# A change to a kernel

A Trainium2 kernel in raw Bass. Each change is traced through the code before it is run; then its result is given, and at the end why.

## The inputs

The reference program's inputs, by name, type and shape:

~~~text
r_items: int32 [2048]
r_users: int32 [2048]
r_history_users: int32 [2048, 100]
L0_rec_item_table: float32 [12500, 128]
L0_rec_user_table: float32 [62500, 128]
L0_rec_W1: float32 [384, 1024]
L0_rec_b1: float32 [1024]
L0_rec_g1: float32 [1024]
L0_rec_be1: float32 [1024]
L0_rec_a1: float32 [1]
L0_rec_W2: float32 [1024, 512]
L0_rec_b2: float32 [512]
L0_rec_g2: float32 [512]
L0_rec_be2: float32 [512]
L0_rec_a2: float32 [1]
L0_rec_W3: float32 [512, 1]
L0_rec_b3: float32 [1]
~~~

## The kernel

This version passes the check below. Parts that the changes do not touch are left out, as marked.

~~~python
import itertools
from contextlib import ExitStack
import concourse.bass as bass
from concourse import mybir
P = 128
F32 = mybir.dt.float32
I32 = mybir.dt.int32
ALU = mybir.AluOpType
ACT = mybir.ActivationFunctionType
AX_X = mybir.AxisListType.X
GROUP = 4
GROUPS = 4
RING = GROUP * GROUPS
MIN_SLOTS = 20
FIRST_SLOTS = RING + 4 * GROUP
TOP = 8
END_SLOTS = GROUP - 1
OWN_SLOTS = 5
DICE_EPS = 0.001
BN_EPS = 1e-05
CHUNK = 256
FILLERS = (10, 8)
SIGNED = 6
def recommender_kernel(nc, items, users, history, item_table, user_table, W1, b1, g1, be1, a1,
                       W2, b2, g2, be2, a2, W3, b3, out):
    B, HIST = history.shape
    N_ITEM, D = item_table.shape
    N_USER = user_table.shape[0]
    D_IN, D1 = W1.shape
    D2 = W2.shape[1]
    TILES = B // P
    KX, M1, M2 = D_IN // P, D1 // P, D2 // P
    spans = [(0, P), (P, P)] + [(b, CHUNK) for b in range(CHUNK, B, CHUNK)]
    N_SPANS = len(spans)
    NARROW = 2
    DIRECT = 4
    QUARTER = 4 * P
    Z_DVE = 2
    FIRST = 2 * P
    Z_POOL = 1
    EARLY = 8
    LOW, HIGH = HIST // 2, HIST - MIN_SLOTS
    BINS = HIGH - LOW + 1
    LAST, LAST_ITEM = N_USER - 1, N_ITEM - 1
    SLOTS = TILES * HIST
    COLS = SLOTS + HIST + 2 * RING
    PAIRS = SLOTS // GROUP + TILES + 1
    assert D == P and D_IN == 3 * P and B % CHUNK == 0 and TILES * P == B
    assert CHUNK == 2 * P and N_USER % 2 == 0 and BINS * TILES <= 512 and 2 * TILES * TILES <= 512
    with ExitStack() as ctx:
        def sb(name, shape, dt=F32):
            return ctx.enter_context(nc.sbuf_tensor(name, shape, dt))
        def sem(name):
            return ctx.enter_context(nc.semaphore(name))
        h1 = sb("h1", [P, M1, B])
# ... lines 56 to 58 left out
        work = sb("work", [P, 3 * M1 * CHUNK])
        WHOSE, OUT = HIST, HIST + 2
        ROW = HIST + 4
        people = wide[:, 0:TILES * ROW].rearrange("p (t x) -> p t x", x=ROW)
        at = TILES * ROW
# ... lines 64 to 131 left out
        dev_sq = rows.rearrange("p j d -> p (j d)")
# ... lines 133 to 148 left out
        mean_of1 = sb("mean_of1", [P, P])
        ones = sb("ones", [P, P])
# ... lines 151 to 164 left out
        shift1 = sb("shift1", [P, M1])
        scale2 = sb("scale2", [P, M2])
        shift2 = sb("shift2", [P, M2])
        col_sum = sb("col_sum", [P, CHUNK])
        sq_sum = sb("sq_sum", [P, CHUNK])
        var_eps = sb("var_eps", [P, 1])
        end_live = sb("end_live", [P, END_SLOTS])
        end_score = sb("end_score", [P, END_SLOTS])
        bn_eps = sb("bn_eps", [P, 1])
        stats3 = sb("stats3", [P, TILES, 6])
        mv3 = sb("mv3", [P, TILES, 2])
        var2 = sb("var2", [P, TILES])
        inv2 = sb("inv2", [P, TILES])
# ... lines 178 to 184 left out
        b1c, g1c, be1c = (par[:, i * M1:(i + 1) * M1] for i in range(3))
        b2c, g2c, be2c, w3c = (par[:, 3 * M1 + i * M2:3 * M1 + (i + 1) * M2] for i in range(4))
        ps = ctx.enter_context(nc.psum_tensor("ps", [P, 8, 512], F32))
# ... lines 188 to 213 left out
        last_l1_ps = [ps[:, (2, 5, 3, 0)[m // 2], (m % 2) * P:(m % 2 + 1) * P] for m in range(M1)]
        def l1_of(t, m):
            return last_l1_ps[m] if t == TILES - 1 else l1_ps[:, m, :]
        avg_ps = [ps[:, 4 + 3 * i, 0:CHUNK] for i in range(2)]
        inv_ps = [ps[:, 5, i * CHUNK:(i + 1) * CHUNK] for i in range(2)]
        var_ps = ps[:, 6, 0:CHUNK]
        counted_ps = [ps[:, i, :] for i in range(3)]
        turned_ps = [ps[:, 3 + i, :] for i in range(2)]
        y_ps = ps[:, 0, 0:TILES]
        weighted_ps = [ps[:, i, :] for i in (5, 6, 7, 1, 2)]
        RING_W = 5
        ids_loaded = [sem(f"ids_loaded{i}") for i in range(2)]
        hist_loaded = [sem(f"hist_loaded{i}") for i in range(2)]
# ... lines 227 to 257 left out
        par_ready = sem("par_ready")
# ... lines 259 to 261 left out
        slot_no_made = sem("slot_no_made")
# ... lines 263 to 270 left out
        stream_over = sem("stream_over")
# ... lines 272 to 297 left out
        normed_other = sem("normed_other")
        normed_first = sem("normed_first")
        col_step = sem("col_step")
        col_summed = sem("col_summed")
        avg_ready = sem("avg_ready")
        dev_ready = sem("dev_ready")
        squared = sem("squared")
        first_squared = sem("first_squared")
        sq_step = sem("sq_step")
        sq_summed = sem("sq_summed")
        var_ready = sem("var_ready")
        rooted = sem("rooted")
        arg_ready = sem("arg_ready")
        gated = sem("gated")
        dice_done = sem("dice_done")
# ... lines 313 to 337 left out
        N_CONSTS = 16
        IDS_FIXED_1, IDS_FIXED_2 = 6, 14
        BINS_READ = 29
        N_FIRST, N_IDENT = 2, 4
        def hold(eng, semaphore, value):
            if not isinstance(value, int) or value > 0:
                eng.wait_ge(semaphore, value)
        def hold_apart(eng, semaphore, value):
            hold(eng, semaphore, value)
            if not isinstance(value, int):
                eng.sem_inc(passed, 1)
        def end_of(eng, t):
            return eng.value_load(ends[0:1, t + 1:t + 2], min_val=MIN_SLOTS * (t + 1), max_val=HIST * (t + 1))
        def more_of(eng, i):
            return eng.value_load(more[0:1, i:i + 1], min_val=1, max_val=TILES - OWN_SLOTS)
        def chunk(c):
            return slice(spans[c][0], spans[c][0] + spans[c][1])
        def tiles_of(c):
            return range(spans[c][0] // P, (spans[c][0] + spans[c][1]) // P)
        def dev_of(c):
            return dev[c % 3][:, 0:M1 * spans[c][1]]
        def by_block(flat, m):
            return flat.rearrange("p (m b) -> p m b", m=m)
        def stats_of(c):
            return () if c == 0 else (0, slice(0, CHUNK)) if c == 1 else (c - 1, chunk(c))
        def by_other(c):
            return range(3, M1) if c == 0 else range(0, M1) if c in (2, 4) else range(5, M1) if c == 3 else range(M1 - 2, M1)
        def z_before(q):
            return 0 if q == 0 else 2 * (M2 - Z_DVE) if q == 1 else 2 * (M2 - Z_DVE) + M2 - Z_POOL + (q - 2) * M2
        def others(c):
            return sum(len(by_other(x)) for x in range(1, c + 1))
        block = ctx.enter_context(nc.Block())
        @block.sync
        def _(sp):
            for i, of in enumerate((users, items)):
                sp.dma_start(ids_raw[:, i * TILES:(i + 1) * TILES], of.rearrange("(p t) -> p t", t=TILES)).then_inc(ids_loaded[i], 16)
            for i in range(2):
                half = slice(i * M1, (i + 1) * M1)
                sp.dma_start(hist_raw.rearrange("p (t h) -> p t h", h=HIST)[:, half, :],
                             history.rearrange("(p t) h -> p t h", t=TILES)[:, half, :]).then_inc(hist_loaded[i], 16)
            sp.dma_start(last_row[:, :], user_table[LAST:LAST + 1, :].to_broadcast([P, D])).then_inc(last_loaded, 16)
            sp.dma_start(last_item[:, :], item_table[LAST_ITEM:LAST_ITEM + 1, :].to_broadcast([P, D])).then_inc(last_loaded, 16)
# ... lines 380 to 393 left out
        def _(pool):
# ... lines 395 to 403 left out
            nc.gpsimd.memset(edge_no[:, :], N_USER / 2 - LAST + 0.5).then_inc(consts_made, 1)
            nc.gpsimd.memset(ones[:, :], 1.0).then_inc(consts_made, 1)
            nc.gpsimd.iota(bin_no[:, :], [[1, BINS]], base=LOW, channel_multiplier=0,
                           allow_small_or_imprecise_dtypes=True).then_inc(consts_made, 1)
# ... lines 408 to 418 left out
            nc.gpsimd.affine_select(out=not_after[:, :, :], in_=not_after[:, :, :], compare_op=ALU.is_ge, fill=0.0,
                                    base=0, pattern=[[1, TILES], [-1, TILES]], channel_multiplier=0).then_inc(consts_made, 1)
            nc.gpsimd.memset(mean_of1[:, :], 1.0 / D1).then_inc(slot_no_made, 1)
            nc.gpsimd.memset(var_eps[:, :], D1 * DICE_EPS).then_inc(slot_no_made, 1)
            nc.gpsimd.memset(bn_eps[:, :], BN_EPS).then_inc(slot_no_made, 1)
            nc.gpsimd.iota(slot_no, [[1, COLS]], base=0, channel_multiplier=0,
                           allow_small_or_imprecise_dtypes=True).then_inc(slot_no_made, 1)
            def set_flags(i):
                pool.wait_ge(prep, (IDS_FIXED_1, IDS_FIXED_2)[i])
                nc.gpsimd.tensor_scalar(people[:, :, OUT + i], ids_fix[:, i * TILES:(i + 1) * TILES], float((LAST, LAST_ITEM)[i]), None,
                                        ALU.is_equal).then_inc(flags_set, 1)
            def gather_own(i, of, idx):
                nc.gpsimd.indirect_dma_start(of, None, (user_table, item_table)[i],
                                             bass.IndirectOffsetOnAxis(idx, 0)).then_inc(own_landed[i], 16)
# ... lines 433 to 444 left out
            def gather(q, j):
                s = q * GROUP + j
                nc.gpsimd.indirect_dma_start(rows[:, s, :], None, user_table,
                                             bass.IndirectOffsetOnAxis(slot_idx[:, s:s + 1], 0)).then_inc(landed[s], 16)
            def relay(q, count):
                for j in range(GROUP):
                    pool.wait_ge(landed[q * GROUP + j], count)
                    pool.sem_inc(arrived, 1)
# ... lines 453 to 475 left out
            def normalise(c):
                for k in by_other(c):
                    nc.gpsimd.tensor_scalar(h1[:, k, chunk(c)], h1[:, k, chunk(c)], scale1[:, k:k + 1],
                                            shift1[:, k:k + 1], ALU.mult, ALU.add).then_inc(normed_other, 1)
# ... lines 480 to 531 left out
        def _(dve):
# ... lines 533 to 607 left out
            def find_places(t, j, of=slice(0, M1)):
                shape = [P, of.stop - of.start, P]
                nc.vector.scalar_tensor_tensor(places[:, of, j, :],
                                               rank.rearrange("p (m j) -> p m j", j=2)[:, of, j].unsqueeze(2).to_broadcast(shape),
                                               -float(t * P), col_no[:, 0:P].unsqueeze(1).to_broadcast(shape),
                                               ALU.add, ALU.is_equal).then_inc(places_found, 1)
            def find_own_places(i, t):
                shape = [P, OWN_SLOTS, P]
                nc.vector.scalar_tensor_tensor(own_places[i], own_rank[:, i, 0:OWN_SLOTS].unsqueeze(2).to_broadcast(shape),
                                               -float(t * P), col_no[:, 0:P].unsqueeze(1).to_broadcast(shape),
                                               ALU.add, ALU.is_equal).then_inc(own_places_found[i], 1)
                with dve.Fori(0, own_more[i]) as s:
                    hold(dve, more_used[i], own_more[i] * t + s + 1)
                    nc.vector.scalar_tensor_tensor(more_places[i][:, :], own_rank[:, i, bass.ds(s + OWN_SLOTS, 1)].to_broadcast([P, P]),
                                                   -float(t * P), col_no[:, 0:P],
                                                   ALU.add, ALU.is_equal).then_inc(more_found[i], 1)
# ... lines 624 to 634 left out
            def find_top(t, before):
                hold_apart(dve, keys_cut, before)
                nc.vector.max(top[:, :], ranked[:, t % 2, 0:HIST]).then_inc(top_found, 1)
            def hand_top(col, before):
                hold(dve, top_found, before + 1)
                nc.vector.tensor_scalar(stream[:, bass.ds(col, TOP)], top[:, :], -1.0, float(LAST), ALU.mult, ALU.add).then_inc(sorted_out, 1)
            def cut_top(t, before):
                hold_apart(dve, sorted_out, before + 1)
                of = ranked[:, t % 2, 0:HIST]
                nc.vector.match_replace(of, top[:, :], of, 0.0).then_inc(keys_cut, 1)
# ... lines 645 to 674 left out
            def slots_of(t):
                return dve.value_load(tile_slots[0:1, t:t + 1], min_val=MIN_SLOTS, max_val=HIST)
            def rounds_of(slots):
                return (slots + (TOP - 1)) >> 3
# ... lines 679 to 699 left out
            def layer1_stats(t):
                dve.wait_ge(l1_kept, M1 * (t + 1))
                for m in range(M1):
                    nc.vector.bn_stats(stats1[:, m, t, :], h1[:, m, t * P:(t + 1) * P]).then_inc(stats_done, 1)
            def weigh(g, t, op, bound, feed=False, round_no=None):
                hold(dve, arrived, g * GROUP + GROUP)
                at = bass.ds((g & (GROUPS - 1)) * GROUP, GROUP)
                pair = bass.ds(g * GROUP + t * GROUP, GROUP)
                nc.vector.tensor_tensor(prod[:, :, :], rows[:, at, :], user_now.unsqueeze(1).to_broadcast([P, GROUP, D]),
                                        ALU.mult).then_inc(multiplied, 1)
                if round_no is not None:
                    col = (round_no * TOP + begin[t + 1]).with_bounds(max_val=COLS - TOP)
                    find_top(t + 1, sorted_before[t] + round_no)
                hold(dve, multiplied, g + (t + 1))
                nc.vector.tensor_reduce(raw[:, pair], prod[:, :, :], AX_X, ALU.add).then_inc(dotted, 1)
                if round_no is not None:
                    hand_top(col, sorted_before[t] + round_no)
                hold(dve, dotted, g + (t + 1))
                nc.vector.scalar_tensor_tensor(score[:, pair], slot_no[:, bass.ds(g * GROUP, GROUP)], bound, raw[:, pair],
                                               op, ALU.mult).then_inc(scored, 1)
                if round_no is not None:
                    cut_top(t + 1, sorted_before[t] + round_no)
                if feed:
                    nc.vector.tensor_copy(slot_idx[:, at], stream[:, bass.ds(g * GROUP + RING, GROUP)]).then_inc(idx_ready, 1)
            next_slots = slots_of(1)
            def weigh_end(g, t, bound):
                nc.vector.tensor_scalar(end_live[:, :], slot_no[:, bass.ds(g * GROUP, END_SLOTS)], bound, None,
                                        ALU.is_lt).then_inc(end_marked, 1)
                dve.wait_ge(end_marked, 1)
                for j in range(END_SLOTS):
                    hold_apart(dve, arrived, g * GROUP + (j + 1))
                    nc.vector.scalar_tensor_tensor(prod[:, j, :], rows[:, bass.ds((g & (GROUPS - 1)) * GROUP + j, 1), :].squeeze(1),
                                                   end_live[:, j:j + 1], user_now, ALU.mult, ALU.mult,
                                                   accum_out=end_score[:, j:j + 1]).then_inc(end_scored, 1)
            sorted_before = [first_rounds]
            for t in range(TILES):
# ... lines 736 to 768 left out
                def group(r):
                    if isinstance(r, int) and not t:
                        return r
                    return (dve.snap(r + g0) if t else r).with_bounds(max_val=HIST * (t + 1) // GROUP - 1)
                from_begin = ends_f[:, t:t + 1]
                if last:
# ... lines 775 to 782 left out
                    dve.wait_ge(bn_step[0], M1)
                    nc.vector.memset(stats1[:, :, t - 2, 3], float((TILES - 2) * P)).then_inc(bn_step[0], 1)
                    nc.vector.tensor_tensor(stats1[:, :, t - 2, 4], mv[:, :, 0], b1c, ALU.subtract).then_inc(bn_step[0], 1)
                    nc.vector.tensor_scalar(stats1[:, :, t - 2, 5], mv[:, :, 1], float((TILES - 2) * P), None, ALU.mult).then_inc(bn_step[0], 1)
                    means = stats1[:, :, t - 1, :].rearrange("p m (h s) -> p m h s", s=3)[:, :, :, 1]
                    nc.vector.tensor_tensor(means, means, b1c.unsqueeze(2).to_broadcast([P, M1, 2]), ALU.subtract).then_inc(bn_step[0], 1)
                    with dve.Fori(GROUPS, g1 - g0) as r:
                        weigh(group(r), t, ALU.is_ge, from_begin, True)
                elif t == 0:
                    rounds = rounds_of(next_slots)
                    sorted_before.append(sorted_before[t] + rounds)
                    for i in range(2):
                        weigh(group(i), t, ALU.is_ge, from_begin, True)
# ... lines 796 to 848 left out
            dve.wait_ge(bn_step[0], n + 4)
            nc.vector.tensor_tensor(shift1[:, :], be1c, bn_m[:, :], ALU.subtract).then_inc(bn_ready[0], 1)
            dve.wait_ge(l1_kept, M1 * TILES)
            dve.wait_ge(bn_ready[0], 1)
            for k in by_other(0):
                nc.vector.tensor_scalar(h1[:, k, chunk(0)], h1[:, k, chunk(0)], scale1[:, k:k + 1],
                                        shift1[:, k:k + 1], ALU.mult, ALU.add).then_inc(normed_first, 1)
            def center(c):
                w = spans[c][1]
                dve.wait_ge(avg_ready, c + 1)
                if c >= 3:
                    dve.wait_ge(dice_done, 2 * (c - 2))
                nc.vector.tensor_tensor(by_block(dev_of(c), M1), h1[:, :, chunk(c)],
                                        avg_ps[c % 2][:, 0:w].unsqueeze(1).to_broadcast([P, M1, w]),
                                        ALU.subtract).then_inc(dev_ready, 1)
            def halve_squares(c, first):
                w = spans[c][1]
                sq = by_block(dev_sq[:, 0:M1 * w], M1)
                if first:
                    dve.wait_ge(squared, c)
                    nc.vector.tensor_tensor(sq[:, 0:4, :], sq[:, 0:4, :], sq[:, 4:8, :], ALU.add).then_inc(sq_step, 1)
                else:
                    dve.wait_ge(sq_step, 2 * c - 1)
                    nc.vector.tensor_tensor(sq[:, 0:2, :], sq[:, 0:2, :], sq[:, 2:4, :], ALU.add).then_inc(sq_step, 1)
                    dve.wait_ge(sq_step, 2 * c)
                    dve.wait_ge(var_ready, c)
                    nc.vector.tensor_tensor(sq_sum[:, 0:w], sq[:, 0, :], sq[:, 1, :], ALU.add).then_inc(sq_summed, 1)
            def halve_blocks(c, first):
                w = spans[c][1]
                half = by_block(col_tree[:, 0:4 * w], 4)
                if first:
                    dve.wait_ge(normed_act, sum(M1 - len(by_other(x)) for x in range(c + 1)))
                    dve.wait_ge(normed_other, others(c))
                    if c > DIRECT:
                        dve.wait_ge(col_summed, c - DIRECT)
                    nc.vector.tensor_tensor(half, h1[:, 0:4, chunk(c)], h1[:, 4:8, chunk(c)], ALU.add).then_inc(col_step, 1)
                else:
                    dve.wait_ge(col_step, 2 * (c - DIRECT) + 1)
                    nc.vector.tensor_tensor(half[:, 0:2, :], half[:, 0:2, :], half[:, 2:4, :], ALU.add).then_inc(col_step, 1)
                    dve.wait_ge(col_step, 2 * (c - DIRECT) + 2)
                    if c > DIRECT:
                        dve.wait_ge(avg_ready, c)
                    nc.vector.tensor_tensor(col_sum[:, 0:w], half[:, 0, :], half[:, 1, :], ALU.add).then_inc(col_summed, 1)
            def scale(c):
                w = spans[c][1]
                dve.wait_ge(rooted, c + 1)
                m = M1 if c else M1 // 2
                for k in range(0, M1, m):
                    of = by_block(dev_of(c), M1)[:, k:k + m, :]
                    nc.vector.tensor_tensor(of, of, inv_ps[c % 2][:, 0:w].unsqueeze(1).to_broadcast([P, m, w]),
                                            ALU.mult).then_inc(arg_ready, 1)
            def mix(c):
                if c == 0:
                    dve.wait_ge(par_ready, 6)
                for half in (slice(0, 4), slice(4, M1)):
                    dve.wait_ge(gated, c + 2 if c else half.stop // 4)
                    nc.vector.scalar_tensor_tensor(h1[:, half, chunk(c)], by_block(dev_of(c), M1)[:, half, :], over[:, 0:1],
                                                   h1[:, half, chunk(c)], ALU.add, ALU.mult).then_inc(dice_done, 1)
            def count_chunk(c):
                at, users_at = stats_of(c)
                dve.wait_ge(l2_kept, M2 * (c + 1))
                for k in range(M2):
                    nc.vector.bn_stats(stats2[:, k, at, :], h2[:, k, users_at]).then_inc(l2_stats_done, 1)
            center(0)
            center(1)
            scale(0)
            halve_squares(1, True)
            halve_squares(1, False)
            mix(0)
            center(2)
            scale(1)
            halve_squares(2, True)
            halve_squares(2, False)
            mix(1)
            scale(2)
            center(3)
            mix(2)
            for c in range(3, N_SPANS):
                halve_squares(c, True)
                if c + 1 < N_SPANS:
# ... lines 929 to 948 left out
            dve.wait_ge(bn_step[1], M2 + 2)
            nc.vector.tensor_tensor(shift2[:, :], be2c, bn_m[:, 0:M2], ALU.subtract).then_inc(bn_ready[1], 1)
            dve.wait_ge(bn_ready[1], 1)
            for users_at, k in itertools.product((slice(0, FIRST), slice(FIRST, QUARTER)), range(Z_DVE)):
                of = h2[:, k, users_at]
                nc.vector.tensor_scalar(of, of, scale2[:, k:k + 1], shift2[:, k:k + 1], ALU.mult, ALU.add).then_inc(z_first, 1)
            def count(t):
                dve.wait_ge(z_for_count, t + 1)
                nc.vector.bn_stats(stats3[:, t, :], counted_ps[t % 3]).then_inc(z_counted, 1)
            def aggregate(t):
                dve.wait_ge(z_counted, t + 1)
                nc.vector.bn_aggr(mv3[:, t, :], stats3[:, t, :]).then_inc(bn_step[1], 1)
            def spread(of):
                dve.wait_ge(bn_step[1], M2 + 2 + of.stop)
                nc.vector.tensor_scalar(var2[:, of], mv3[:, of, 1], float(D2), D2 * DICE_EPS,
                                        ALU.mult, ALU.add).then_inc(var2_ready, 1)
            def make_args(of):
                nc.vector.scalar_tensor_tensor(minus_arg[:, of], mv3[:, of, 0], -1.0, inv2[:, of],
                                               ALU.mult, ALU.mult).then_inc(arg2_ready, 1)
            def sum_up(t):
                dve.wait_ge(gated2, t + 1)
                dve.wait_ge(z_weighted, t + 1)
                nc.vector.scalar_tensor_tensor(gate[:, t, :], gate[:, t, :], over[:, 1:2], weighted_ps[t % RING_W],
                                               ALU.add, ALU.mult, accum_out=y_sum[:, t:t + 1]).then_inc(y_summed, 1)
# ... lines 973 to 997 left out
        def _(act):
# ... lines 999 to 1021 left out
            def keep_rows(t):
                act.wait_ge(rows_placed, t + 1)
                if t >= 2:
                    act.wait_ge(user_kept, t - 1)
                    act.wait_ge(item_set, t - 1)
                nc.scalar.activation(ranked[:, t % 2, :], rows_ps, ACT.Copy).then_inc(tile_kept, 1)
                nc.scalar.activation(whose[:, t, :], rows_ps[:, WHOSE:WHOSE + 2], ACT.Copy).then_inc(whose_kept, 1)
# ... lines 1029 to 1037 left out
            def keep_layer1(t, first):
                if t < TILES - 1:
                    act.wait_ge(l1_done, 2 * t + first // 4 + 1)
                for m in range(first, first + 4):
                    if t == TILES - 1 and m % 2 == 0:
                        act.wait_ge(stats_done, M1 * t + m + 2)
                    nc.scalar.activation(h1[:, m, t * P:(t + 1) * P], l1_of(t, m), ACT.Identity,
                                         bias=b1c[:, m:m + 1]).then_inc(l1_kept, 1)
# ... lines 1046 to 1075 left out
            for t in range(TILES):
# ... lines 1077 to 1081 left out
                nc.scalar.activation(last_scaled[:, :], last_row[:, :], ACT.Copy,
                                     scale=last_weight[:, 0:1]).then_inc(last_ready, 1)
                for i in range(GROUPS):
                    scale_rows(g0 + i, t)
# ... lines 1086 to 1101 left out
                if t == 0:
                    act.wait_ge(par_ready, 2)
                act.wait_ge(pooled, t + 1)
                if t < TILES - 1:
# ... lines 1106 to 1110 left out
            act.wait_ge(aggregated, M1)
            act.wait_ge(slot_no_made, 4)
            nc.scalar.activation(bn_r[:, :], mv_end[:, :, 1], ACT.Abs_reciprocal_sqrt, bias=bn_eps[:, 0:1]).then_inc(bn_rooted[0], 1)
            act.wait_ge(bn_ready[0], 1)
            def normalise(c):
                for k in range(M1):
                    if k not in by_other(c):
                        nc.scalar.activation(h1[:, k, chunk(c)], h1[:, k, chunk(c)], ACT.Identity,
                                             bias=shift1[:, k:k + 1], scale=scale1[:, k:k + 1]).then_inc(normed_act, 1)
            def take_root(c):
                w = spans[c][1]
                act.wait_ge(var_ready, c + 1)
                if c >= 2:
                    act.wait_ge(arg_ready, c)
                nc.scalar.activation(inv_ps[c % 2][:, 0:w], var_ps[:, 0:w], ACT.Abs_reciprocal_sqrt,
                                     bias=var_eps[:, 0:1]).then_inc(rooted, 1)
            def square(c):
                if c > 1:
                    act.wait_ge(sq_summed, c - 1)
                elif c:
                    act.wait_ge(var_ready, 1)
                else:
                    act.wait_ge(stream_over, 1)
                act.wait_ge(dev_ready, c + 1)
                n = M1 * spans[c][1]
                if c:
                    nc.scalar.activation(dev_sq[:, 0:n], dev_of(c), ACT.Square).then_inc(squared, 1)
                else:
                    for half in (slice(0, n // 2), slice(n // 2, n)):
                        nc.scalar.activation(dev_sq[:, half], dev_of(c)[:, half], ACT.Square).then_inc(first_squared, 1)
            def open_gate(c):
                n = M1 * spans[c][1] // (1 if c else 2)
                for k in range(1 if c else 2):
                    act.wait_ge(arg_ready, c + 2 if c else k + 1)
                    of = dev_of(c)[:, k * n:(k + 1) * n]
                    nc.scalar.activation(of, of, ACT.Sigmoid).then_inc(gated, 1)
            def keep_layer2(c):
                w = spans[c][1]
                for k in range(M2):
                    act.wait_ge(l2_done, 2 * c + k // 2 + 1)
                    nc.scalar.activation(h2[:, k, chunk(c)], l2_ps[c % 2][:, k, 0:w], ACT.Identity,
                                         bias=b2c[:, k:k + 1], scale=rest[:, 0:1]).then_inc(l2_kept, 1)
            normalise(0)
            normalise(1)
            square(0)
            normalise(3)
            take_root(0)
            square(1)
            open_gate(0)
            take_root(1)
            square(2)
            open_gate(1)
            take_root(2)
            keep_layer2(0)
            open_gate(2)
            for c in range(3, N_SPANS):
                square(c)
                keep_layer2(c - 2)
                take_root(c)
                if c + 2 < N_SPANS:
# ... lines 1171 to 1174 left out
            act.wait_ge(bn_step[1], M2)
            nc.scalar.activation(bn_r[:, 0:M2], mv[:, 0:M2, 1], ACT.Abs_reciprocal_sqrt, bias=bn_eps[:, 0:1]).then_inc(bn_rooted[1], 1)
            act.wait_ge(bn_ready[1], 1)
            def normalise_z(k, of):
                nc.scalar.activation(h2[:, k, of], h2[:, k, of], ACT.Identity, bias=shift2[:, k:k + 1],
                                     scale=scale2[:, k:k + 1]).then_inc(z_normed, 1)
            for k in range(Z_DVE, M2):
                normalise_z(k, slice(0, FIRST))
# ... lines 1183 to 1187 left out
            act.wait_ge(var2_ready, 1)
            nc.scalar.activation(inv2[:, 0:EARLY], var2[:, 0:EARLY], ACT.Abs_reciprocal_sqrt).then_inc(rooted2, 1)
            for t in range(TILES):
                if t == 0 or t == EARLY:
                    act.wait_ge(arg2_ready, 1 if t == 0 else 2)
                act.wait_ge(z_turned, t + 1)
                nc.scalar.activation(gate[:, t, :], turned_ps[t % 2], ACT.Sigmoid, bias=minus_arg[:, t:t + 1],
                                     scale=inv2[:, t:t + 1]).then_inc(gated2, 1)
        @block.tensor
        def _(pe):
            pe.wait_ge(consts_made, N_IDENT)
            pe.wait_ge(slots_counted, 2)
            for i in range(2):
                upto = ids_upto[:, (i + 1) * TILES - 1:(i + 1) * TILES]
                mm = nc.tensor.transpose(most_ps[:, i, :], upto, ident[:, :])
            mm.then_inc(most_turned, 1)
            pe.wait_ge(consts_made, N_CONSTS)
            def warm_up(count):
                for _ in range(count):
                    nc.tensor.matmul(filler_ps, ident[:, :], not_before[:, :], start=True, stop=True)
            pe.wait_ge(hist_fixed, 2)
            warm_up(FILLERS[0])
            pe.wait_ge(bins_counted, 1)
            nc.tensor.matmul(bins_ps, ones[:, :], bin_rows[:, :], start=True, stop=True).then_inc(bins_summed, 1)
            nc.tensor.matmul(before_ps, not_before[:, :], bin_rows[:, :], start=True, stop=True).then_inc(bins_summed, 1)
            pe.wait_ge(prep, BINS_READ)
            warm_up(FILLERS[1])
            def place_keys(t, j):
                if t:
                    pe.wait_ge(places_found, 2 * t + 3 + j)
                if j == 0 and t:
                    pe.wait_ge(tile_kept, t)
                    pe.wait_ge(whose_kept, t)
                for m in range(M1):
                    if t == 0 and m % 4 == 0:
                        pe.wait_ge(places_found, 2 * j + m // 4 + 1)
                    mm = nc.tensor.matmul(rows_ps, places[:, m, j, :], people[:, 2 * m + j, :],
                                          start=(j == 0 and m == 0), stop=(j == 1 and m == M1 - 1), skip_group_check=True)
                if j == 1:
                    mm.then_inc(rows_placed, 1)
# ... lines 1228 to 1235 left out
                def first(s):
                    return nc.tensor.matmul(of, own_places[i][:, s, :], own_rows[i][:, s, :], start=(i == 0 and s == 0),
                                            stop=(i == 1 and s == OWN_SLOTS - 1), skip_group_check=True)
# ... lines 1239 to 1261 left out
            def keep_busy(count):
                for _ in range(count):
                    nc.tensor.matmul(idle_ps, ident[:, :], ident[:, :], start=True, stop=True)
            def layer1_own(t, blocks):
                if blocks.start == 0:
                    pe.wait_ge(both_kept, t + 1)
                if t:
                    pe.wait_ge(l1_kept, M1 * (t - 1) + blocks.stop)
                for m in blocks:
                    for k, of in ((0, P), (2, 0)):
                        nc.tensor.matmul(l1_of(t, m), w1[:, k, m * P:(m + 1) * P], both_T[:, of:of + P],
                                         start=(k == 0 and (m == blocks.start or t == TILES - 1 and m % 2 == 0)), stop=False, skip_group_check=True)
            def layer1_pooled(t):
                if t == TILES - 1:
                    pe.wait_ge(pooled_kept, t + 1)
                else:
                    pe.wait_ge(both_kept, t + 2)
                for m in range(M1):
                    mm = nc.tensor.matmul(l1_of(t, m), w1[:, 1, m * P:(m + 1) * P],
                                          pooled_T[:, :] if t == TILES - 1 else both_T[:, 2 * P:3 * P],
                                          start=False, stop=True, skip_group_check=True)
                    if m % 4 == 3 or (t == TILES - 1 and m % 2):
                        mm.then_inc(l1_done, 1)
            def add_rows(g, t, first=False):
                if not isinstance(g, int):
                    g = pe.snap(g).with_bounds(max_val=HIST * (t + 1) // GROUP - 1)
                at = (g & (GROUPS - 1)) * (GROUP * D)
                if not isinstance(g, int) and t < TILES - 1:
                    at = pe.snap(at)
                hold(pe, rows_free, g + 1)
                if t == TILES - 1:
                    for j in range(GROUP):
                        mm = nc.tensor.matmul(pooled_ps, end_rows[:, j, :], ident[:, :], start=(first and j == 0), stop=False,
                                              skip_group_check=True)
                else:
                    mm = nc.tensor.matmul(ps[:, 1, :], ident[:, :], scaled[:, bass.ds(at, GROUP * D)], start=first, stop=False,
                                          skip_group_check=True)
                mm.then_inc(pair_summed, 1)
            def add_end(t):
                if t == TILES - 1:
                    for j in range(END_SLOTS):
                        pe.wait_ge(slot_scaled, j + 1)
                        mm = nc.tensor.matmul(pooled_ps, end_rows[:, j, :], ident[:, :], start=False, stop=False,
                                              skip_group_check=True)
                else:
                    pe.wait_ge(end_scaled, t + 1)
                    mm = nc.tensor.matmul(quarter_ps, ident[:, :], end_rows[:, :, :], start=False, stop=False,
                                          skip_group_check=True)
                mm.then_inc(pooled, 1)
            for t in range(TILES):
                begin.append(end_of(pe, t))
# ... lines 1313 to 1342 left out
                add_rows(g0 + 2, t)
                layer1_own(t, range(0, 4))
                add_rows(g0 + 3, t)
                if t == 0:
                    place_keys(2, 0)
                layer1_own(t, range(4, M1))
                with pe.Fori(g0 + GROUPS, g1) as g:
                    add_rows(g, t)
                if t + 2 < TILES:
                    place_keys(t + 2, 1)
                if t == TILES - 1:
                    keep_busy(3)
                add_end(t)
# ... lines 1356 to 1358 left out
            pe.wait_ge(w2_loaded, 16)
            pe.wait_ge(slot_no_made, 4)
            pe.wait_ge(l1_kept, M1 * TILES)
            def product(c, o):
                w = spans[c][1]
                if o == 0 and c >= 2:
                    pe.wait_ge(l2_kept, M2 * (c - 1))
                for k in range(M1):
                    if o == 0 and k % 4 == 0:
                        pe.wait_ge(dice_done, 2 * c + k // 4 + 1)
                    mm = nc.tensor.matmul(l2_ps[c % 2][:, o, 0:w], w2[:, k, o * P:(o + 1) * P], h1[:, k, chunk(c)],
                                          start=(k == 0), stop=(k == M1 - 1))
                if o % 2:
                    mm.then_inc(l2_done, 1)
            def average(c, blocks):
                w = spans[c][1]
                if c >= 2:
                    pe.wait_ge(dev_ready, c - 1)
                for k in blocks:
                    if k in by_other(c):
                        pe.wait_ge(normed_other if c else normed_first, (others(c - 1) if c else 0) + k - by_other(c).start + 1)
                    else:
                        pe.wait_ge(normed_act, sum(M1 - len(by_other(x)) for x in range(c)) + k + 1)
                    mm = nc.tensor.matmul(avg_ps[c % 2][:, 0:w], mean_of1[:, :], h1[:, k, chunk(c)],
                                          start=(k == 0), stop=(k == M1 - 1))
                if blocks.stop == M1:
                    mm.then_inc(avg_ready, 1)
            def average_sum(c):
                pe.wait_ge(dev_ready, c - 1)
                pe.wait_ge(col_summed, c - DIRECT + 1)
                nc.tensor.matmul(avg_ps[c % 2][:, 0:spans[c][1]], mean_of1[:, :], col_sum[:, 0:spans[c][1]],
                                 start=True, stop=True).then_inc(avg_ready, 1)
            def variance(c):
                w = spans[c][1]
                if c:
                    pe.wait_ge(rooted, c)
                    pe.wait_ge(sq_summed, c)
                    mm = nc.tensor.matmul(var_ps[:, 0:w], ones[:, :], sq_sum[:, 0:w], start=True, stop=True)
                else:
                    for k in range(M1):
                        if k % 4 == 0:
                            pe.wait_ge(first_squared, k // 4 + 1)
                        mm = nc.tensor.matmul(var_ps[:, 0:w], ones[:, :], dev_sq[:, k * w:(k + 1) * w],
                                              start=(k == 0), stop=(k == M1 - 1))
                mm.then_inc(var_ready, 1)
            average(0, range(M1))
            average(1, range(M1))
            variance(0)
            average(2, range(M1))
            average(3, range(M1))
            variance(1)
            for o in range(M2):
                product(0, o)
            variance(2)
            for o in range(M2):
                product(1, o)
            for c in range(2, N_SPANS):
                product(c, 0)
                if c + 1 < N_SPANS:
                    variance(c + 1)
                product(c, 1)
                if c + 2 < N_SPANS:
# ... lines 1421 to 1423 left out
            def turn_to_count(t):
# ... lines 1425 to 1436 left out
                for k in range(M2):
                    mm = nc.tensor.transpose(counted_ps[t % 3][:, k * P:(k + 1) * P], h2[:, k, t * P:(t + 1) * P], ident[:, :])
                mm.then_inc(z_for_count, 1)
            def turn(t):
                if t >= 2:
                    pe.wait_ge(gated2, t - 1)
                for k in range(M2):
                    mm = nc.tensor.transpose(turned_ps[t % 2][:, k * P:(k + 1) * P], h2[:, k, t * P:(t + 1) * P], ident[:, :])
                mm.then_inc(z_turned, 1)
            def turn_weighted(t):
                pe.wait_ge(zw_pool, M2 * (t * P // QUARTER + 1))
                if t >= RING_W:
                    pe.wait_ge(y_summed, t - RING_W + 1)
                elif t >= 3:
                    pe.wait_ge(z_counted, max(u for u in range(TILES) if u % 3 == t - 2) + 1)
                for k in range(M2):
                    mm = nc.tensor.transpose(weighted_ps[t % RING_W][:, k * P:(k + 1) * P], zw[:, k, t * P:(t + 1) * P], ident[:, :])
                mm.then_inc(z_weighted, 1)
            def move_home(t):
                if t < TILES - 1:
                    pe.wait_ge(y_moved, t + 1)
                else:
                    pe.wait_ge(last_moved, 1)
                mm = nc.tensor.matmul(y_ps, back[:, t, :], y_placed[:, t, :], start=(t == 0), stop=(t == TILES - 1),
                                      skip_group_check=True)
                if t == TILES - 1:
                    mm.then_inc(y_home, 1)
            pe.wait_ge(l2_kept, M2 * (N_SPANS - 1))
            for _ in range(18):
# ... lines 1466 to 1484 left out
_INS = ['r_items', 'r_users', 'r_history_users', 'L0_rec_item_table', 'L0_rec_user_table', 'L0_rec_W1', 'L0_rec_b1',
        'L0_rec_g1', 'L0_rec_be1', 'L0_rec_a1', 'L0_rec_W2', 'L0_rec_b2', 'L0_rec_g2', 'L0_rec_be2', 'L0_rec_a2',
        'L0_rec_W3', 'L0_rec_b3']
_OUTS = [((2048, 1), 'float32')]
def kernel(**inputs):
# ... lines 1490 to 1495 left out
    for name in _INS:
        a = _np.ascontiguousarray(inputs[name])
        arrays[f"in_{name}_dram"] = a
        args.append(nc.dram_tensor(f"in_{name}_dram", a.shape, _mybir.dt.from_np(a.dtype), kind="ExternalInput").ap())
    for i, (shape, dtype) in enumerate(_OUTS):
        dt = _mybir.dt.from_np(_np.dtype(dtype))
        args.append(nc.dram_tensor(f"out_{i}_dram", shape, dt, kind="ExternalOutput").ap())
# ... lines 1503 to 1507 left out
~~~

## The check

Each version is built for the chip and then run in the instruction-level simulator with its race detector on. The run must end, and the outputs must be finite and agree with the reference within bounds. A version can fail by a data race, a semaphore race, a deadlock, NaN or inf, wrong values, a read of memory that it has not written, or a refusal by the build. The simulator fills memory that was never written with NaN and refuses most reads of bytes that still belong to an earlier tile. The race detector takes semaphore waits and drains, with what follows from them, as order. Queue order serves between TensorE's matmuls and transposes, except in the row-tile case below; on another engine it does not order a compute instruction's write after an earlier compute instruction's read, whatever the distance. It also counts as data races, when nothing orders them, two engines on one PSUM bank and 32-partition quadrant, reads included; two matmuls from different row tiles of one tiling mode into one bank and quadrant; and two Pool instructions in which different Q7 cores both read or both write the same 16 partitions, the cores being counted from each operand's start partition. A wait on an engine's compute instruction covers its earlier compute instructions. Most reads of SBUF or PSUM bytes last written under another tensor's name are refused, padding included.

## Change 1, to the kernel above

~~~diff
--- before.py
+++ after.py
@@ -33,7 +33,8 @@
     spans = [(0, P), (P, P)] + [(b, CHUNK) for b in range(CHUNK, B, CHUNK)]
     N_SPANS = len(spans)
     NARROW = 2
-    DIRECT = 4
+    DIRECT = 3
+    ROOT_D1 = 32.0
     QUARTER = 4 * P
     Z_DVE = 2
     FIRST = 2 * P
@@ -45,7 +46,7 @@
     SLOTS = TILES * HIST
     COLS = SLOTS + HIST + 2 * RING
     PAIRS = SLOTS // GROUP + TILES + 1
-    assert D == P and D_IN == 3 * P and B % CHUNK == 0 and TILES * P == B
+    assert ROOT_D1 * ROOT_D1 == D1 and D == P and D_IN == 3 * P and B % CHUNK == 0 and TILES * P == B
     assert CHUNK == 2 * P and N_USER % 2 == 0 and BINS * TILES <= 512 and 2 * TILES * TILES <= 512
     with ExitStack() as ctx:
         def sb(name, shape, dt=F32):
@@ -168,6 +169,9 @@
         col_sum = sb("col_sum", [P, CHUNK])
         sq_sum = sb("sq_sum", [P, CHUNK])
         var_eps = sb("var_eps", [P, 1])
+        pivot = sb("pivot", [P, 3])
+        mean_sq = sb("mean_sq", [P, 2, P])
+        var_sum = sb("var_sum", [P, 2, P])
         end_live = sb("end_live", [P, END_SLOTS])
         end_score = sb("end_score", [P, END_SLOTS])
         bn_eps = sb("bn_eps", [P, 1])
@@ -217,6 +221,8 @@
         avg_ps = [ps[:, 4 + 3 * i, 0:CHUNK] for i in range(2)]
         inv_ps = [ps[:, 5, i * CHUNK:(i + 1) * CHUNK] for i in range(2)]
         var_ps = ps[:, 6, 0:CHUNK]
+        sq_ps = [ps[:, 6 - 3 * c, 0:P] for c in range(2)]
+        pivot_ps = ps[:, 6, 2 * P:2 * P + M1]
         counted_ps = [ps[:, i, :] for i in range(3)]
         turned_ps = [ps[:, 3 + i, :] for i in range(2)]
         y_ps = ps[:, 0, 0:TILES]
@@ -303,6 +309,11 @@
         dev_ready = sem("dev_ready")
         squared = sem("squared")
         first_squared = sem("first_squared")
+        squares_summed = sem("squares_summed")
+        mean_squared = sem("mean_squared")
+        var_found = sem("var_found")
+        pivot_summed = sem("pivot_summed")
+        pivot_step = sem("pivot_step")
         sq_step = sem("sq_step")
         sq_summed = sem("sq_summed")
         var_ready = sem("var_ready")
@@ -361,7 +372,7 @@
         def stats_of(c):
             return () if c == 0 else (0, slice(0, CHUNK)) if c == 1 else (c - 1, chunk(c))
         def by_other(c):
-            return range(3, M1) if c == 0 else range(0, M1) if c in (2, 4) else range(5, M1) if c == 3 else range(M1 - 2, M1)
+            return range(0, M1) if c < 5 else range(M1 - 2, M1)
         def z_before(q):
             return 0 if q == 0 else 2 * (M2 - Z_DVE) if q == 1 else 2 * (M2 - Z_DVE) + M2 - Z_POOL + (q - 2) * M2
         def others(c):
@@ -786,6 +797,11 @@
                     nc.vector.tensor_scalar(stats1[:, :, t - 2, 5], mv[:, :, 1], float((TILES - 2) * P), None, ALU.mult).then_inc(bn_step[0], 1)
                     means = stats1[:, :, t - 1, :].rearrange("p m (h s) -> p m h s", s=3)[:, :, :, 1]
                     nc.vector.tensor_tensor(means, means, b1c.unsqueeze(2).to_broadcast([P, M1, 2]), ALU.subtract).then_inc(bn_step[0], 1)
+                    dve.wait_ge(pivot_summed, 1)
+                    nc.vector.tensor_reduce(pivot[:, 0:1], pivot_ps, AX_X, ALU.add).then_inc(pivot_step, 1)
+                    dve.wait_ge(pivot_step, 1)
+                    for i, by in enumerate((-1.0, -ROOT_D1)):
+                        nc.vector.tensor_scalar(pivot[:, 1 + i:2 + i], pivot[:, 0:1], by, None, ALU.mult).then_inc(pivot_step, 1)
                     with dve.Fori(GROUPS, g1 - g0) as r:
                         weigh(group(r), t, ALU.is_ge, from_begin, True)
                 elif t == 0:
@@ -865,14 +881,19 @@
                 w = spans[c][1]
                 sq = by_block(dev_sq[:, 0:M1 * w], M1)
                 if first:
-                    dve.wait_ge(squared, c)
+                    dve.wait_ge(squared, c - 1)
                     nc.vector.tensor_tensor(sq[:, 0:4, :], sq[:, 0:4, :], sq[:, 4:8, :], ALU.add).then_inc(sq_step, 1)
                 else:
-                    dve.wait_ge(sq_step, 2 * c - 1)
+                    dve.wait_ge(sq_step, 2 * c - 3)
                     nc.vector.tensor_tensor(sq[:, 0:2, :], sq[:, 0:2, :], sq[:, 2:4, :], ALU.add).then_inc(sq_step, 1)
-                    dve.wait_ge(sq_step, 2 * c)
-                    dve.wait_ge(var_ready, c)
+                    dve.wait_ge(sq_step, 2 * c - 2)
+                    if c > 2:
+                        dve.wait_ge(var_ready, c - 2)
                     nc.vector.tensor_tensor(sq_sum[:, 0:w], sq[:, 0, :], sq[:, 1, :], ALU.add).then_inc(sq_summed, 1)
+            def find_variance(c):
+                dve.wait_ge(squares_summed, c + 1)
+                dve.wait_ge(mean_squared, c + 1)
+                nc.vector.tensor_tensor(var_sum[:, c, :], sq_ps[c], mean_sq[:, c, :], ALU.subtract).then_inc(var_found, 1)
             def halve_blocks(c, first):
                 w = spans[c][1]
                 half = by_block(col_tree[:, 0:4 * w], 4)
@@ -909,17 +930,19 @@
                 dve.wait_ge(l2_kept, M2 * (c + 1))
                 for k in range(M2):
                     nc.vector.bn_stats(stats2[:, k, at, :], h2[:, k, users_at]).then_inc(l2_stats_done, 1)
+            find_variance(0)
             center(0)
+            scale(0)
+            mix(0)
+            find_variance(1)
             center(1)
-            scale(0)
-            halve_squares(1, True)
-            halve_squares(1, False)
-            mix(0)
+            scale(1)
+            mix(1)
             center(2)
-            scale(1)
+            halve_blocks(3, True)
             halve_squares(2, True)
             halve_squares(2, False)
-            mix(1)
+            halve_blocks(3, False)
             scale(2)
             center(3)
             mix(2)
@@ -1119,25 +1142,35 @@
                                              bias=shift1[:, k:k + 1], scale=scale1[:, k:k + 1]).then_inc(normed_act, 1)
             def take_root(c):
                 w = spans[c][1]
-                act.wait_ge(var_ready, c + 1)
-                if c >= 2:
+                if c < 2:
+                    act.wait_ge(var_found, c + 1)
+                else:
+                    act.wait_ge(var_ready, c - 1)
                     act.wait_ge(arg_ready, c)
-                nc.scalar.activation(inv_ps[c % 2][:, 0:w], var_ps[:, 0:w], ACT.Abs_reciprocal_sqrt,
+                nc.scalar.activation(inv_ps[c % 2][:, 0:w], var_sum[:, c, :] if c < 2 else var_ps[:, 0:w], ACT.Abs_reciprocal_sqrt,
                                      bias=var_eps[:, 0:1]).then_inc(rooted, 1)
+            def square_first(c):
+                parts = M1 // 2 if c == 0 else 1
+                for i in range(parts):
+                    at = slice(i * (M1 // parts), (i + 1) * (M1 // parts))
+                    if c == 0:
+                        act.wait_ge(normed_first, at.stop)
+                    else:
+                        act.wait_ge(normed_other, others(c))
+                    nc.scalar.activation(by_block(dev_sq[:, c * M1 * P:(c + 1) * M1 * P], M1)[:, at, :], h1[:, at, chunk(c)], ACT.Square,
+                                         bias=pivot[:, 1:2]).then_inc(first_squared, 1)
+            def square_mean(c):
+                act.wait_ge(avg_ready, c + 1)
+                nc.scalar.activation(mean_sq[:, c, :], avg_ps[c][:, 0:P], ACT.Square, bias=pivot[:, 2:3],
+                                     scale=ROOT_D1).then_inc(mean_squared, 1)
             def square(c):
-                if c > 1:
-                    act.wait_ge(sq_summed, c - 1)
-                elif c:
-                    act.wait_ge(var_ready, 1)
+                if c > 2:
+                    act.wait_ge(sq_summed, c - 2)
                 else:
-                    act.wait_ge(stream_over, 1)
+                    act.wait_ge(squares_summed, 2)
                 act.wait_ge(dev_ready, c + 1)
                 n = M1 * spans[c][1]
-                if c:
-                    nc.scalar.activation(dev_sq[:, 0:n], dev_of(c), ACT.Square).then_inc(squared, 1)
-                else:
-                    for half in (slice(0, n // 2), slice(n // 2, n)):
-                        nc.scalar.activation(dev_sq[:, half], dev_of(c)[:, half], ACT.Square).then_inc(first_squared, 1)
+                nc.scalar.activation(dev_sq[:, 0:n], dev_of(c), ACT.Square).then_inc(squared, 1)
             def open_gate(c):
                 n = M1 * spans[c][1] // (1 if c else 2)
                 for k in range(1 if c else 2):
@@ -1150,18 +1183,19 @@
                     act.wait_ge(l2_done, 2 * c + k // 2 + 1)
                     nc.scalar.activation(h2[:, k, chunk(c)], l2_ps[c % 2][:, k, 0:w], ACT.Identity,
                                          bias=b2c[:, k:k + 1], scale=rest[:, 0:1]).then_inc(l2_kept, 1)
-            normalise(0)
-            normalise(1)
-            square(0)
-            normalise(3)
+            act.wait_ge(stream_over, 1)
+            act.wait_ge(pivot_step, 3)
+            square_first(0)
+            square_mean(0)
             take_root(0)
-            square(1)
+            square_first(1)
             open_gate(0)
+            square_mean(1)
             take_root(1)
+            open_gate(1)
             square(2)
-            open_gate(1)
+            keep_layer2(0)
             take_root(2)
-            keep_layer2(0)
             open_gate(2)
             for c in range(3, N_SPANS):
                 square(c)
@@ -1346,6 +1380,10 @@
                 if t == 0:
                     place_keys(2, 0)
                 layer1_own(t, range(4, M1))
+                if t == TILES - 1:
+                    pe.wait_ge(slot_no_made, 4)
+                    pe.wait_ge(par_ready, 1)
+                    nc.tensor.matmul(pivot_ps, mean_of1[:, :], be1c, start=True, stop=True).then_inc(pivot_summed, 1)
                 with pe.Fori(g0 + GROUPS, g1) as g:
                     add_rows(g, t)
                 if t + 2 < TILES:
@@ -1388,30 +1426,38 @@
                 pe.wait_ge(col_summed, c - DIRECT + 1)
                 nc.tensor.matmul(avg_ps[c % 2][:, 0:spans[c][1]], mean_of1[:, :], col_sum[:, 0:spans[c][1]],
                                  start=True, stop=True).then_inc(avg_ready, 1)
+            def sum_squares(c, blocks):
+                for k in blocks:
+                    if c == 0 and k % 2 == 0 or k == 0:
+                        pe.wait_ge(first_squared, k // 2 + 1 if c == 0 else M1 // 2 + 1)
+                    mm = nc.tensor.matmul(sq_ps[c], ones[:, :], dev_sq[:, (c * M1 + k) * P:(c * M1 + k + 1) * P],
+                                          start=(k == 0), stop=(k == M1 - 1))
+                if blocks.stop == M1:
+                    mm.then_inc(squares_summed, 1)
             def variance(c):
                 w = spans[c][1]
-                if c:
-                    pe.wait_ge(rooted, c)
-                    pe.wait_ge(sq_summed, c)
-                    mm = nc.tensor.matmul(var_ps[:, 0:w], ones[:, :], sq_sum[:, 0:w], start=True, stop=True)
-                else:
-                    for k in range(M1):
-                        if k % 4 == 0:
-                            pe.wait_ge(first_squared, k // 4 + 1)
-                        mm = nc.tensor.matmul(var_ps[:, 0:w], ones[:, :], dev_sq[:, k * w:(k + 1) * w],
-                                              start=(k == 0), stop=(k == M1 - 1))
-                mm.then_inc(var_ready, 1)
-            average(0, range(M1))
+                pe.wait_ge(rooted, c)
+                pe.wait_ge(sq_summed, c - 1)
+                nc.tensor.matmul(var_ps[:, 0:w], ones[:, :], sq_sum[:, 0:w], start=True, stop=True).then_inc(var_ready, 1)
+            average(0, range(0, 4))
+            sum_squares(0, range(0, 2))
+            average(0, range(4, 6))
+            sum_squares(0, range(2, 4))
+            average(0, range(6, M1))
+            sum_squares(0, range(4, M1))
             average(1, range(M1))
-            variance(0)
+            sum_squares(1, range(M1))
+            product(0, 0)
             average(2, range(M1))
-            average(3, range(M1))
-            variance(1)
-            for o in range(M2):
+            for o in range(1, M2):
                 product(0, o)
+            product(1, 0)
             variance(2)
-            for o in range(M2):
-                product(1, o)
+            product(1, 1)
+            pe.wait_ge(var_found, 2)
+            product(1, 2)
+            average_sum(3)
+            product(1, 3)
             for c in range(2, N_SPANS):
                 product(c, 0)
                 if c + 1 < N_SPANS:
~~~

### Trace

1. Hunks in order.
 - `DIRECT` goes 4 to 3; `ROOT_D1 = 32.0` and an assert are added.
 - New SBUF: `pivot` [P,3], `mean_sq` and `var_sum` [P,2,P].
 - New PSUM views: `sq_ps` (bank 6 cols 0:128; bank 3 cols 0:128) and `pivot_ps` (bank 6 cols 256:264).
 - Five semaphores are added.
 - `by_other` is all blocks for c < 5.
 - DVE: pivot steps in the last tile, renumbered `halve_squares`, new `find_variance`, new call order.
 - ACT: `take_root`, `square_first`, `square_mean`, `square`, new order.
 - PE: pivot matmul, `sum_squares`, renumbered `variance`, new order.

2. Sizes. The assert gives D1 = 1024, so M1 = 8. B = 2048, TILES = 16, N_SPANS = 9, and M2 = 4 goes with the unrolled product(1, 0..3). SBUF growth is about 2 KiB; the total cannot be formed. Five more semaphores go against the 256 on the core, of which some are reserved, and the printed names do not come near that count.

3. Does the new formula give the same value? `pivot_ps` is the partition sum of be1c over 1024 for each of 8 columns, and the reduce gives p, the mean of be1. Columns 1 and 2 become -p and -32p. `square_first` gives (h-p)², summed with `ones`. `square_mean` gives (32·mean - 32p)² = 1024(mean-p)². The difference is the sum of squared deviations, which is what the old `variance(0)` produced; `var_eps` keeps its scale. Cancellation is limited, because p is near the mean of the normalised rows.

4. Pivot matmul. PE waits `slot_no_made` 4 (mean_of1 written) and `par_ready` 1. Could be1c be late? ACT waits `par_ready` 2 at t == 0 before it keeps layer 1, and PE in tile 15 waits `l1_kept` 8*14+8, so at least 2 increments lie behind it. `take_parameters` is left out; which increment writes be1c is not printed. Bank 6's other users in tile 15 are in the left-out lines; of those printed, the last tile's layer 1 uses banks 2, 5, 3, 0, and tile 14's outputs are already kept by that wait.

5. Can DVE's `wait_ge(pivot_summed, 1)` block PE? PE first needs `rows_free` for four groups and `l1_kept` 120. DVE's loop starts at GROUPS, so the first four groups are weighed earlier (lines 775-782 left out), and it has just rewritten statistics of tile 14, which come after `l1_kept` 120. No cycle appears. pivot_step goes 1, then 3; DVE waits 1, ACT waits 3.

6. Normalising counts. For c = 0 DVE increments `normed_first` 8 times; `average(0)` waits k+1, and `square_first(0)` waits 2, 4, 6, 8. others(1)=8, others(2)=16, others(3)=24, others(4)=32, others(5)=34. `average(1)` waits 1..8, `average(2)` 9..16, `halve_blocks(3)` 24. The Pool calls are left out; the counts fit one call per c from 1 in order. The `normed_act` wait in halve_blocks(3) is 0, which holds at once. ACT drops normalise(0), (1), (3), whose block lists are now empty; span 5 now starts at count 0 and ends at 6.

7. `dev_sq` lies over `rows`. The old first square also waited `dev_ready`. Is the earlier use still ordered? `normed_first` comes after all DVE weighing, and DVE had waited `l1_kept` 128 from ACT, so ACT's own reads of rows are covered as well. `square_first(0)` fills 0:1024 and `square_first(1)` fills 1024:2048. `square(2)` overwrites all 2048 after `squares_summed` 2, when PE has read both. `square(3)` waits `sq_summed` 1, from halve_squares(2).

8. Squares counts. `halve_squares(2)`: squared 1, sq_step 1 then 2, waits 1 and 2. c = 3: squared 2, waits 3 and 4, and `var_ready` 1, so variance(2) has read `sq_sum`. `variance(2)` waits rooted 2, sq_summed 1; take_root(2) waits var_ready 1. c = 8: squared 7, sq_step 13 and 14, var_ready 6, all produced. `sum_squares(0)` waits first_squared 1..4; `sum_squares(1)` waits 5.

9. Bank 4 and 7 reads. PSUM reads by two engines on one bank collide, as the Trainium skill's PSUM page says. `square_mean(0)` and `center(0)` both read bank 4. DVE runs `find_variance(0)` first, and its `dve.wait_ge(mean_squared, c + 1)` puts center(0) after the ACT read. Bank 7 is the same with value 2. `average(2)` waits dev_ready 1 and `average_sum(3)` waits dev_ready 2, each after both reads.

10. Bank 5 holds both `inv_ps` halves. Can take_root(1) write while scale(0) reads? ACT's open_gate(0) waits arg_ready 2, both halves of scale(0). take_root(2) waits only arg_ready 2 itself, while scale(1) makes 3; but open_gate(1) stands before it and waits 3. For c = 3, open_gate(2) waits 4. Closed.

11. Banks 6 and 3. Pivot is read before pivot_step 1, and sum_squares(0) needs ACT squares behind pivot_step 3. find_variance(0) reads bank 6; variance(2) overwrites it after rooted 2, behind var_found 1. The open average(0) group is in bank 4, so its interleaving with sum_squares(0) clears none of its bits. For bank 3, PE had waited `l1_kept` 128. `l2_ps` is left out; the `var_found` 2 wait before product(1, 2) fits its second half being bank 3, with product(1, 0) and (1, 1) in bank 2. find_variance takes one PSUM and one SBUF input, which is legal.

12. Writes into h1. mix(0) overwrites what ACT's square_first(0) reads; find_variance(0) waited `squares_summed` 1, which follows those squares. mix(1) has squares_summed 2. mix(3) follows halve_blocks(3) through col_summed and avg_ready 4.

13. Column sums with DIRECT 3. Span 3: col_step waits 1, 2; col_summed 1; average_sum(3) waits 1 and makes avg_ready 4. Span 4: waits col_summed 1, col_step 3 and 4, avg_ready 4. Later calls are left out, yet nothing before the old loop handled span 4, so the loop starts there. Where `col_tree` lies is not printed.

14. Cycle search. PE: product(0,0) needs mix(0), which needs gated 2, then arg_ready 2, rooted 1, var_found 1; all upstream. average(2) then feeds center(2), square(2), halve_squares(2), variance(2). product(1,0) needs mix(1), which precedes center(2). keep_layer2(0) needs product(0,3), issued before product(1,0). average_sum(3) feeds center(3), then mix(2) serves product(2,0). No loop.

15. Weighing. No printed line yields a fault. The riskiest new access is ACT's read of `avg_ps` beside DVE's `center`, closed by `dve.wait_ge(mean_squared, c + 1)`. What remains is bank 6 in the last tile, `col_tree` and the Pool order, all in unseen lines. The forecast is a pass.

Verdict before the run: it passes the check (chance of passing: 79 in 100).

### Result

The version failed with a data race.

~~~text
RaceCondition: Single-core race (core 0)
READ(work) without proper synchronization with prior op WRITE(work) which is DVE instruction #1083, but this READ is only synchronized with DVE instructions through #1082.
Prior Instruction I-7287 : DVE TensorTensor wait:S[avg_ready]>=1 out=[dt.float32@work_set:[[6144, 128], [1, 1024]]] in=[dt.float32@h1_set:[[16384, 128], [2048, 8], [1, 128]], dt.float32@ps_set+2048:[[4096, 128], [0, 8], [1, 128]]] op=AluOpType.subtract  update:S[dev_ready]++1
Current Instruction I-7289 : DVE TensorTensor wait:S[rooted]>=1 out=[dt.float32@work_set:[[6144, 128], [1, 512]]] in=[dt.float32@work_set:[[6144, 128], [1, 512]], dt.float32@ps_set+2560:[[4096, 128], [0, 4], [1, 128]]] op=AluOpType.mult  update:S[arg_ready]++1
~~~

## Trying a fix

The message names two DVE instructions: #1083 is `center(0)`, writing 1024 columns of `work` after `avg_ready` 1; the reader is the first half of `scale(0)`, 512 columns, waiting only `rooted` 1. Before the change, `take_root(0)` waited `var_ready` 1, which followed `square(0)` and its `dev_ready` 1. Now `take_root` waits `var_found` for c < 2, and `find_variance(0)` is issued before `center(0)`, so its chain covers only DVE instructions through #1082. `scale(1)` has the same gap: `rooted` 2 follows `find_variance(1)`, ahead of `center(1)`. From c = 2 on, `var_ready` again follows `squared` and `dev_ready`. A repair needs `dev_ready` c + 1 before the in-place multiply. In `scale` it closes both spans; in `take_root` it would tie the root to the centring needlessly.

~~~diff
--- before.py
+++ after.py
@@ -913,4 +913,5 @@
             def scale(c):
                 w = spans[c][1]
+                dve.wait_ge(dev_ready, c + 1)
                 dve.wait_ge(rooted, c + 1)
                 m = M1 if c else M1 // 2
~~~

`dev_ready` reaches c + 1 with `center(c)`, issued earlier on DVE in the printed order, so the wait orders both halves of `scale(0)` and `scale(1)` behind their writes and cannot close a cycle. No count or space changes. The run stopped at this early access, so a later race may be hidden: the place of `col_tree`, used sooner with `DIRECT` 3, and the Pool order lie in left-out lines. The printed counts hold, so a pass is likely. Chance of passing: 83 in 100.

The patched version passed the check.

The pass confirms that `dve.wait_ge(dev_ready, c + 1)` closes the race; the patched version was not run on a chip. It cures the fault, since in the printed lines only `center` increments `dev_ready`, once for each span. From c = 2 on the wait repeats order that `rooted` already carries. No part of the change is given up. A wait in `take_root` for c < 2, the other place, would order the same accesses, but the root could then no longer run beside `center`. That `scale(1)` needs its wait was not tested alone.

## Why change 1 failed

The Trainium skill's VectorE page gives the rule: a same-engine read after a write needs a semaphore, and the pipeline flush that follows each VectorE op does not replace it. The check would also take an explicit drain instruction as order; none stands here. Before the change, span 1 had it through `dev_ready` 2, `squared`, `sq_summed` and `var_ready` 2. Whether a chip gives wrong values here is unclear: the stale bytes measured there for a tile are the writer's last columns, while `scale(0)` starts with the first half and `scale(1)` reaches the tail at its end.

The trace in hindsight. No step tested `scale` against `center` on `dev`. Step 7 asked "The old first square also waited `dev_ready`. Is the earlier use still ordered?" but pursued only `rows` and `dev_sq`, not what that wait had passed on to `rooted`. Step 10 examined `scale(0)` for bank 5 alone. Step 14 wrote the chain "rooted 1, var_found 1; all upstream", which is sound against deadlock, but did not ask which DVE instruction that chain still covers.

Step 15 then said "No printed line yields a fault" and put the remaining risk in unseen lines, though `center`, `scale`, `take_root` and the call order are all printed. Following `rooted` 1 back to its last DVE increment would have ended at `find_variance(0)`, one call too early. The semaphore counts in steps 6, 8, 10 and 13 hold.

To carry over. When a change shortens or reroutes a wait chain, trace the waits that remain before a read back to the last instruction of the writing engine that they still cover. Check that this lies at or after the write being read, also when writer and reader are adjacent on VectorE.
